# Windowed cross-attention with residual, then a sparsely routed expert feed-forward layer

A Trainium2 kernel in raw Bass, and a series of changes to it. Each change is traced through the code, then its result is given.

The kernel runs three phases: normalisation and the Q, K and V projections into DRAM scratch, windowed attention with the output projection, and a routed expert layer. In each phase every engine walks the same list of steps and executes its own kinds, so an order between engines exists only where a semaphore is awaited. In the attention phase a unit is one head of one 128-query tile, 128 units per batch. PE writes scores to PSUM, the vector engine masks them, ACT exponentiates, GpSimd normalises, PE transposes, and a later step multiplies by V. The tail of batch `b - 1` and its output projection run inside the walk of batch `b`, and `done(b, per_batch, number)` turns a step number into a running count above a `CREDIT` of 64.

## The inputs

The reference program's inputs, by name, type and shape:

~~~text
x: float32 [8, 1024, 512]
ctx_1024: float32 [8, 1024, 512]
L0_xattn_Wq: float32 [512, 512]
L0_xattn_bq: float32 [512]
L0_xattn_Wk: float32 [512, 512]
L0_xattn_bk: float32 [512]
L0_xattn_Wv: float32 [512, 512]
L0_xattn_bv: float32 [512]
L0_xattn_Wo: float32 [512, 512]
L0_xattn_bo: float32 [512]
L0_ffn_expert_sel: float32 [16, 512]
L0_ffn_keys: float32 [16, 512, 128]
L0_ffn_values: float32 [16, 128, 512]
L0_ffn_route_scale: float32 [1]
~~~

## The kernel

This version passes the check below. Parts that the changes do not touch are left out, as marked.

~~~python
from contextlib import ExitStack
import concourse.bass as bass
from concourse import mybir
ALU = mybir.AluOpType
ACT = mybir.ActivationFunctionType
F32 = mybir.dt.float32
F32R = mybir.dt.float32r
BF16 = mybir.dt.bfloat16
AX_X = mybir.AxisListType.X
P = 128
B, SEQ, D = 8, 1024, 512
HEADS, DK = 16, 32
C = D // P
NT = SEQ // P
HG = P // DK
TILES = C * NT
GROUP = NT * HG
UNITS = C * GROUP
HALF = SEQ // 2
NE, TOPK = 16, 4
BLK = 512
NB = B * SEQ // BLK
TB = BLK // P
EPS = 1e-5
SCALE = 1.0 / float(DK) ** 0.5
MASKED = -1e30
BIG = 3e38
CREDIT = 64
LAG = 6
RING = 8
NSM = 4
NQT = 4
NBANK = 8
NSTAGE = 4
PRODUCTS = ((0, 0), (0, 1), (1, 0))
LOAD_QK = 16 * 6
LOAD_IN = 16 * 2
class Steps:
    def __init__(self, items):
        self.items = items
        self.total = {}
        self.ordinal = {}
        self.seen = {}
        for it in items:
            self.seen[it] = dict(self.total)
# ... lines 46 to 57 left out
def project_steps(par, prepare_next, load_next):
# ... lines 59 to 66 left out
    for n, job in enumerate(jobs):
        for it in at.pop(n, []) + [("job", *job)]:
            items.append(it)
            if it[0] == "job":
                for earlier in waiting:
                    items += leave(earlier)
                waiting = [it[1:]]
    assert not at
    return items + leave(waiting[0])
def first_project_steps():
    items = [("load", 0), ("load", 1)]
# ... lines 78 to 82 left out
def attention_steps(mine, after, ahead):
    at = {}
    def put(slot, *steps):
        at.setdefault(slot, []).extend(steps)
    def exists(n):
        return mine if n >= 0 else after
    if mine:
        if not after:
            put(-1, ("load_qk", 0), ("load_v", 0))
        for g in range(C if ahead else C - 1):
            put(g * GROUP, ("load_qk", g + 1))
            put(g * GROUP + 12, ("load_v", g + 1))
        put(UNITS - 36, ("o_move",))
    if after:
        put(0, ("load_res", 0), ("load_res", 1))
        put(5, ("res_bias", 0))
        put(9, ("res_bias", 1))
        for t in range(NT):
            s0 = 12 + 9 * t
            for third in range(3):
                put(s0 + third, ("out", t, third))
            put(s0 + 3, ("out_evac", t), ("store", t))
            if t + 2 < NT:
                put(s0 + 3, ("load_res", t + 2))
                put(s0 + 11, ("res_bias", t + 2))
    items = []
    for s in range(-1, UNITS):
        if s >= 0:
            if mine:
                items += [("score", s)]
            if s % 2 and exists(s - 3):
                items += [("invert", (s - 3) // 2), ("norm", s - 3), ("norm", s - 2)]
            if exists(s - LAG):
                items += [("turn", s - LAG)]
            u = s - LAG - 2
            if u % HG == HG - 1 and exists(u):
                tile = u // HG
                t = tile % NT
                items += [("pv", k) for k in ([tile - 1] if t else []) + ([tile] if t == NT - 1 else [])]
            u = s - LAG - 4
            if u % HG == HG - 1 and exists(u):
                g, t = divmod(u // HG, NT)
                if t in (NT // 2 + 1, NT - 1):
                    items += [("o_evac", g, 0 if t == NT // 2 + 1 else 1)]
        items += at.pop(s, [])
    assert not at
    return items
def prepare(par, t):
    return [("ln3_stats", par, t), ("ln3_rstd", par, t), ("ln3_apply", par, t)]
ROUTE = ("logits", "logits_evac", "logits_turn", "sigmoid", "choose", "weigh", "gates_turn", "gates_evac")
def block_steps(par, last):
    at = {}
    if not last:
# ... lines 136 to 155 left out
def build_kernel(nc, x, ctx_in, wq, bq, wk, bk, wv, bv, wo, bo, sel, keys, values, route_scale, out):
    xf = x.rearrange("b s d -> (b s) d")
    cf = ctx_in.rearrange("b s d -> (b s) d")
    outf = out.rearrange("b s d -> (b s) d")
    x2f = nc.dram_tensor("x2_scratch", (B * SEQ, D), F32, kind="Internal").ap()
    qk_scratch = {q: nc.dram_tensor(f"{q}_scratch", (2, D, B * SEQ), F32, kind="Internal").ap() for q in "qk"}
    v_scratch = nc.dram_tensor("v_scratch", (B * SEQ, D), F32, kind="Internal").ap()
    with ExitStack() as whole:
        def sem(name):
            return whole.enter_context(nc.semaphore(name))
        psum = [whole.enter_context(nc.psum_tensor(f"bank{i}", [P, 512], F32)) for i in range(8)]
        def wait_alone(eng, semaphore, value):
            eng.wait_ge(semaphore, value)
            if not isinstance(value, int) and eng.engine in waited:
                eng.sem_inc(waited[eng.engine], 1)
        def rounds_of(first, steady, final, count):
            def rounds(eng, walk):
                def before(b):
                    return lambda k: b * steady.total.get(k, 0) + first.total.get(k, 0)
                walk(first, Count(first, lambda k: 0), 0, True)
# ... lines 176 to 217 left out
        ident = whole.enter_context(nc.sbuf_tensor("ident", [P, P], F32))
        ident_bf = whole.enter_context(nc.sbuf_tensor("ident_bf", [P, P], BF16))
        pick = whole.enter_context(nc.sbuf_tensor("pick", [P, NE], BF16))
        half_neg = whole.enter_context(nc.sbuf_tensor("half_neg", [P, 1], F32))
        scale_col = whole.enter_context(nc.sbuf_tensor("scale_col", [P, 1], F32))
        with ExitStack() as attention:
            wo_w = [attention.enter_context(nc.sbuf_tensor(f"wo_{n}", [P, C, D], F32R)) for n in ("hi", "lo")]
            bias_o = attention.enter_context(nc.sbuf_tensor("bias_o", [P, D], F32))
            window = attention.enter_context(nc.sbuf_tensor("window", [P, 3 * P], F32))
            with ExitStack() as phase1:
                def sb(name, shape, dt=F32):
                    return phase1.enter_context(nc.sbuf_tensor(name, shape, dt))
# ... lines 230 to 233 left out
                with nc.sbuf_tensor("w_raw", [P, 4, C, D], F32) as w_raw, nc.Block() as block:
                    @block.sync
                    def _(sp):
                        for n, src in enumerate((wq, wk, wv, wo)):
                            sp.dma_start(w_raw[:, n], src.rearrange("(c p) n -> p c n", p=P)).then_inc(got_weight, 16)
                        for n, src in (("q", bq), ("k", bk)):
                            sp.dma_start(bias[n][:], src.rearrange("(c p) -> p c", p=P),
# ... lines 241 to 246 left out
                    def _(act):
                        act.wait_ge(got_weight, 64)
                        for n, name in enumerate("qkvo"):
                            act.copy(w[name][0][:], w_raw[:, n]).then_inc(weight_hi, 1)
                    @block.vector
                    def _(dve):
# ... lines 253 to 257 left out
                    def _(pool):
# ... lines 259 to 262 left out
                        pool.memset(pick[:], 0.0).then_inc(pool_own, 1)
                        pool.memset(window[:], 0.0).then_inc(pool_own, 1)
                        pool.memset(half_neg[:], -0.5)
                        pool.wait_ge(pool_own, 4)
# ... lines 267 to 301 left out
                with nc.Block() as block:
                    @block.sync
                    def _(sp):
                        def walk(steps, n, b, is_first):
                            base = b * (2 * BLK) if isinstance(b, int) else sp.snap(b * (2 * BLK))
                            for it in steps.items:
                                kind, args = it[0], it[1:]
                                if kind == "load":
                                    par = args[0]
                                    at = base + par * BLK + (0 if is_first else 2 * BLK)
                                    if not is_first:
                                        wait_alone(sp, xn_ready, n.ahead("ln_apply", it))
                                        wait_alone(sp, job_full, n.ahead("job", it))
                                    for dst, src in ((x_in, xf), (c_in, cf)):
                                        sp.dma_start(dst[par][:], src[bass.ds(at, BLK), :].rearrange(
                                            "(t p) d -> p t d", p=P)).then_inc(got_in[par], 16)
                                elif kind == "store" and args[0] == "qk":
                                    _, par, g, q = args
                                    _, slot = qk_slot(par, g, q)
                                    wait_alone(sp, job_free, n.upto(("evac", *args)))
                                    sp.dma_start(qk_scratch[q][:, g * P:g * P + P, bass.ds(base + par * BLK, BLK)
                                                               ].rearrange("a p n -> p a n"),
                                                 qk_stage[:, slot].bitcast(F32)).then_inc(qk_stored[slot], 16)
                                elif kind == "store":
                                    _, par, t = args
                                    wait_alone(sp, job_free, n.upto(("evac", *args)))
                                    sp.dma_start(v_scratch[bass.ds(base + (par * BLK + t * P), P), :],
                                                 v_stage[:, t % 2, :]).then_inc(v_stored[t % 2], 16)
# ... lines 330 to 336 left out
                        def walk(steps, n, b, is_first):
                            for it in steps.items:
                                if it[0] == "ln_rstd":
                                    _, par, t = it
                                    wait_alone(pool, stats_done, n.upto(("ln_stats", par, t)))
                                    pool.tensor_tensor(ln_rs[:, t % 2, :], ln_mv[:, t % 2, 1:2], half_neg[:],
                                                       ALU.pow).then_inc(rstd_done, 1)
                        rounds1(pool, walk)
                    @block.scalar
                    def _(act):
                        def walk(steps, n, b, is_first):
                            for it in steps.items:
                                kind, args = it[0], it[1:]
                                if kind != "round":
                                    continue
                                bank = job_bank(n, args)
                                if args[0] == "qk":
                                    _, par, g, q = args
                                    number, slot = qk_slot(par, g, q)
                                    act.wait_ge(qk_stored[slot], b * (16 * 4 * C // NSTAGE)
                                                + (CREDIT + 16 * (number // NSTAGE)))
                                    act.wait_ge(job_full, n.upto(("job", *args)))
                                    act.activation(qk_stage[:, slot, 0, :], bank[:], ACT.Identity,
                                                   bias=bias[q][:, g:g + 1]).then_inc(job_hi, 1)
                                else:
                                    what, par, t = args
                                    dst = (x_t if what == "tx" else c_t)[par][0]
                                    act.wait_ge(job_full, n.upto(("job", *args)))
                                    act.copy(dst[:, :, t * P:t * P + P],
                                             bank[:].rearrange("p (c n) -> p c n", c=C)).then_inc(job_hi, 1)
                        rounds1(act, walk)
                    @block.vector
# ... lines 369 to 417 left out
                    def _(pe):
                        def walk(steps, n, b, is_first):
                            for it in steps.items:
                                kind, args = it[0], it[1:]
                                if kind == "settle":
                                    pe.wait_ge(job_free, CREDIT + 2 * TB)
                                if kind != "job":
                                    continue
                                bank = job_bank(n, args)
                                pe.wait_ge(job_free, n.before("evac") + (CREDIT + n.steps.ordinal[it] - NBANK))
                                if args[0] == "tx":
                                    _, par, t = args
                                    pe.wait_ge(xn_ready, n.upto(("ln_apply", par, t)))
                                    for c in range(C):
                                        last = pe.transpose(bank[:, c * P:c * P + P],
                                                            x_norm[:, t % 2, c * P:c * P + P], ident[:])
                                elif args[0] == "tc":
                                    _, par, t = args
                                    if t == 0:
                                        pe.wait_ge(got_in[par], b * LOAD_IN + (
                                            LOAD_IN if is_first or par else 2 * LOAD_IN))
                                    for c in range(C):
                                        last = pe.transpose(bank[:, c * P:c * P + P],
                                                            c_in[par][:, t, c * P:c * P + P], ident[:])
                                elif args[0] == "qk":
                                    _, par, g, q = args
                                    src = (x_t if q == "q" else c_t)[par]
                                    if g == 0 and q == "q":
                                        pe.wait_ge(job_free, n.ahead("evac", it, behind_turns))
                                    for m, (c, a, s) in enumerate([(c, a, s) for c in range(C) for a, s in PRODUCTS]):
                                        last = pe.matmul(bank[:], w[q][a][:, c, g * P:g * P + P], src[s][:, c, :],
                                                         start=(m == 0), stop=(m == 3 * C - 1))
                                else:
                                    _, par, t = args
                                    for m, (c, s, a) in enumerate([(c, s, a) for c in range(C) for s, a in PRODUCTS]):
                                        last = pe.matmul(bank[:], c_t[par][s][:, c, t * P:t * P + P],
                                                         w["v"][a][:, c, :], start=(m == 0), stop=(m == 3 * C - 1))
                                last.then_inc(job_full, 1)
                        rounds1(pe, walk)
            with ExitStack() as phase2:
                def sb(name, shape, dt=F32):
                    return phase2.enter_context(nc.sbuf_tensor(name, shape, dt))
                stack = {q: [sb(f"stack_{q}{i}", [P, HG, SEQ], F32R) for i in range(2)] for q in "qk"}
                v_group = [sb(f"v_group{i}", [P, NT, P]) for i in range(2)]
                neg_scores = sb("neg_scores", [P, NSM, 3 * P])
                neg_max, row_sum, row_inv = sb("neg_max", [P, RING]), sb("row_sum", [P, RING]), sb("row_inv", [P, RING])
                probs = sb("probs", [P, RING, 3 * P])
                probs_t = sb("probs_t", [P, NQT, HG, 3 * P])
                o_t = [sb(f"o_t_{n}", [P, C, SEQ], F32R) for n in ("hi", "lo")]
                o_new = [sb(f"o_new_{n}", [P, 2, SEQ], F32R) for n in ("hi", "lo")]
                res = sb("res", [P, 2, D])
                score_bank, turn_bank, o_bank, out_bank = psum[0:2], psum[2:4], psum[4:6], psum[6:8]
                def rounds2(eng, walk):
                    walk(attention_steps(True, False, True), 0)
                    with eng.Fori(1, B - 1) as b:
                        walk(attention_steps(True, True, True), b)
                    walk(attention_steps(True, True, False), B - 1)
                    walk(attention_steps(False, True, False), B)
                def done(b, per_batch, number):
                    return b * per_batch + (CREDIT + number + 1)
                def keys_of(t):
                    return (P if t == 0 else 0), (2 * P if t == NT - 1 else 3 * P)
                def unit(u):
                    tile, h = divmod(u, HG)
                    g, t = divmod(tile, NT)
                    return g, t, h
                def move_turned(eng, u, b):
                    g, t, h = unit(u)
                    lo, hi = keys_of(t)
                    wait_alone(eng, pv_done, done(b, TILES, u // HG - NQT + 1))
                    wait_alone(eng, transposed, done(b, UNITS, u))
                    dst = probs_t[:, t % NQT, h, lo:hi]
                    if u % 2 == 0:
                        eng.copy(dst, turn_bank[0][:, lo:hi]).then_inc(pt_by_act, 1)
                    else:
                        eng.tensor_copy(dst, turn_bank[1][:, lo:hi]).then_inc(pt_by_dve, 1)
                def o_place(part, g, half):
                    g %= C
                    cols = slice(half * HALF, half * HALF + HALF)
                    return o_new[part][:, g, cols] if g < 2 else o_t[part][:, g, cols]
                with nc.Block() as block:
                    @block.sync
                    def _(sp):
                        def walk(items, b):
                            here = b * SEQ if isinstance(b, int) else sp.snap(b * SEQ)
                            for it in items:
                                kind, args = it[0], it[1:]
                                if kind == "load_qk":
                                    g = args[0]
                                    token = here + SEQ * (g // C)
                                    wait_alone(sp, scores, done(b, UNITS, (g - 1) * GROUP - 1))
                                    f0 = g % C * P
                                    for q, parts_of in (("q", (0, 0, 1)), ("k", (0, 1, 0))):
# ... lines 511 to 515 left out
                                elif kind == "load_v":
                                    g = args[0]
                                    token = here + SEQ * (g // C)
                                    wait_alone(sp, pv_done, done(b, TILES, (g - 1) * NT - 1))
                                    f0 = g % C * P
                                    sp.dma_start(v_group[g % 2][:], v_scratch[bass.ds(token, SEQ), f0:f0 + P
                                                                              ].rearrange("(t p) d -> p t d", p=P)
                                                 ).then_inc(got_v[g % 2], 16)
                                elif kind == "o_move":
                                    wait_alone(sp, o_free, done(b, 2 * C, 3))
                                    wait_alone(sp, out_full, done(b, NT, -1))
                                    for part in range(2):
                                        sp.dma_start(o_t[part][:, 0:2, :].bitcast(F32),
# ... lines 529 to 534 left out
                                elif kind == "store":
                                    t = args[0]
                                    wait_alone(sp, out_free, done(b, NT, t - NT))
                                    sp.dma_start(x2f[bass.ds(here + (t * P - SEQ), P), :],
                                                 res[:, t % 2, :]).then_inc(stored[t % 2], 16)
                        rounds2(sp, walk)
                        for s in stored:
                            sp.wait_ge(s, CREDIT + 8 * NT * B)
                    @block.gpsimd
                    def _(pool):
                        def walk(items, b):
                            for it in items:
                                kind, args = it[0], it[1:]
                                if kind == "norm":
                                    u = args[0]
                                    g, t, h = unit(u)
                                    lo, hi = keys_of(t)
                                    p = probs[:, u % RING, lo:hi]
                                    wait_alone(pool, inverted, done(b, UNITS // 2, u // 2))
                                    pool.tensor_scalar(p, p, row_inv[:, u % RING:u % RING + 1], 1.0,
                                                       ALU.mult, ALU.mult).then_inc(normed, 1)
                                elif kind == "res_bias":
                                    t = args[0]
                                    wait_alone(pool, got_res[t % 2], b * (8 * NT) + (16 * (t // 2 + 1) - 8 * NT))
                                    pool.tensor_tensor(res[:, t % 2, :], res[:, t % 2, :], bias_o[:],
                                                       ALU.add).then_inc(res_ready, 1)
                        rounds2(pool, walk)
                    @block.scalar
                    def _(act):
                        def walk(items, b):
                            for it in items:
                                kind, args = it[0], it[1:]
                                if kind == "score":
                                    u = args[0]
                                    g, t, h = unit(u)
                                    lo, hi = keys_of(t)
                                    act.wait_ge(transposed, done(b, UNITS, u - RING))
                                    act.wait_ge(masked, done(b, UNITS, u))
                                    act.activation(probs[:, u % RING, lo:hi], neg_scores[:, u % NSM, lo:hi], ACT.Exp,
                                                   bias=neg_max[:, u % RING:u % RING + 1], scale=-1.0,
                                                   accum_out=row_sum[:, u % RING:u % RING + 1]).then_inc(exped, 1)
                                elif kind == "turn" and args[0] % 2 == 0:
                                    move_turned(act, args[0], b)
                                elif kind == "o_evac":
                                    g, half = args
                                    if g not in (0, 1):
                                        act.wait_ge(out_full, done(b, NT, -1 if g > 0 else -1 - NT))
                                    elif not (isinstance(b, int) and b == 0):
                                        act.wait_ge(o_moved, b * 32)
                                    act.wait_ge(pv_done, done(b, TILES, g * NT + (NT // 2 if half == 0 else NT - 1)))
                                    act.copy(o_place(0, g, half), o_bank[half][:]).then_inc(o_hi, 1)
                        rounds2(act, walk)
                    @block.vector
                    def _(dve):
                        def walk(items, b):
                            for it in items:
                                kind, args = it[0], it[1:]
                                if kind == "score":
                                    u = args[0]
                                    g, t, h = unit(u)
                                    lo, hi = keys_of(t)
                                    wait_alone(dve, exped, done(b, UNITS, u - NSM))
                                    wait_alone(dve, scores, done(b, UNITS, u))
                                    dve.tensor_tensor_reduce(out=neg_scores[:, u % NSM, lo:hi],
                                                             in0=score_bank[u % 2][:, lo:hi], in1=window[:, lo:hi],
                                                             scale=-SCALE, scalar=BIG, op0=ALU.add, op1=ALU.min,
                                                             accum_out=neg_max[:, u % RING:u % RING + 1]
                                                             ).then_inc(masked, 1)
                                elif kind == "invert":
                                    u = 2 * args[0]
                                    wait_alone(dve, normed, done(b, UNITS, u + 1 - RING))
                                    wait_alone(dve, exped, done(b, UNITS, u + 1))
                                    dve.reciprocal(row_inv[:, u % RING:u % RING + 2],
                                                   row_sum[:, u % RING:u % RING + 2]).then_inc(inverted, 1)
                                elif kind == "turn" and args[0] % 2 == 1:
                                    move_turned(dve, args[0], b)
                                elif kind == "o_evac":
                                    g, half = args
                                    wait_alone(dve, o_hi, done(b, 2 * C, 2 * g + half))
                                    dve.tensor_tensor(o_place(1, g, half), o_bank[half][:],
                                                      o_place(0, g, half).bitcast(F32),
                                                      ALU.subtract).then_inc(o_free, 1)
                                elif kind == "out_evac":
                                    t = args[0]
                                    wait_alone(dve, res_ready, done(b, NT, t - NT))
                                    wait_alone(dve, out_full, done(b, NT, t - NT))
                                    dve.tensor_tensor(res[:, t % 2, :], out_bank[t % 2][:], res[:, t % 2, :],
                                                      ALU.add).then_inc(out_free, 1)
                        rounds2(dve, walk)
                    @block.tensor
                    def _(pe):
                        def walk(items, b):
                            for it in items:
                                kind, args = it[0], it[1:]
                                if kind == "score":
                                    u = args[0]
                                    g, t, h = unit(u)
                                    lo, hi = keys_of(t)
                                    if u % GROUP == 0:
                                        pe.wait_ge(got_qk[g % 2], b * (LOAD_QK * C // 2) + LOAD_QK * (g // 2 + 1))
                                    pe.wait_ge(masked, done(b, UNITS, u - 2))
                                    pe.matmul(score_bank[u % 2][:, lo:hi],
                                              stack["q"][g % 2][0:3 * DK, h, t * P:t * P + P],
                                              stack["k"][g % 2][0:3 * DK, h, (t - 1) * P + lo:(t - 1) * P + hi],
                                              start=True, stop=True).then_inc(scores, 1)
                                elif kind == "turn":
                                    u = args[0]
                                    g, t, h = unit(u)
                                    lo, hi = keys_of(t)
                                    moved = pt_by_act if u % 2 == 0 else pt_by_dve
                                    pe.wait_ge(moved, done(b, UNITS // 2, u // 2 - 1))
                                    pe.wait_ge(normed, done(b, UNITS, u))
                                    for col in range(lo, hi, P):
                                        last = pe.transpose(turn_bank[u % 2][:, col:col + P],
                                                            probs[:, u % RING, col:col + P], ident[:])
                                    last.then_inc(transposed, 1)
                                elif kind == "pv":
                                    g, k = divmod(args[0], NT)
                                    last_tile = g * NT + min(k + 1, NT - 1)
                                    for moved in (pt_by_act, pt_by_dve):
                                        pe.wait_ge(moved, done(b, UNITS // 2, (last_tile + 1) * HG // 2 - 1))
                                    if k == 0 or k == NT // 2 - 1:
                                        half = 0 if k == 0 else 1
                                        pe.wait_ge(o_free, done(b, 2 * C, 2 * g - 2 + half))
                                    if k == 0:
                                        pe.wait_ge(got_v[g % 2], b * (16 * C // 2) + 16 * (g // 2 + 1))
                                    for half in range(2):
# ... lines 662 to 666 left out
                                        for h in range(HG):
                                            pieces = probs_t[:, q0 % NQT:q0 % NQT + q1 - q0, h, :]
                                            first_col = (k - q0 + 1) * P
                                            moving = diagonal(pieces, first_col, q1 - q0)
                                            col = (q0 * P) % HALF
                                            out_cols = o_bank[half][DK * h:DK * h + DK, col:col + (q1 - q0) * P]
                                            last = pe.matmul(out_cols.rearrange("p (q n) -> p q n", n=P),
                                                             v_group[g % 2][:, k, h * DK:(h + 1) * DK], moving,
                                                             start=begins, stop=True, skip_group_check=True)
                                    last.then_inc(pv_done, 1)
                                elif kind == "out":
                                    t, c_third = args
                                    bank = out_bank[t % 2]
                                    if c_third == 0:
                                        pe.wait_ge(o_moved, b * 32)
                                        pe.wait_ge(o_free, done(b, 2 * C, t // (NT // 2) - 2))
                                        pe.wait_ge(out_free, done(b, NT, t - NT - 2))
                                    products = [(c, a, v) for c in range(C) for a, v in PRODUCTS]
                                    for m in range(c_third * C, c_third * C + C):
                                        c, a, v = products[m]
                                        last = pe.matmul(bank[:], o_t[a][:, c, t * P:t * P + P], wo_w[v][:, c, :],
                                                         start=(m == 0), stop=(m == 3 * C - 1))
                                    if c_third == 2:
                                        last.then_inc(out_full, 1)
                        def diagonal(pieces, first_col, count):
                            ap = pieces[:, :, first_col:first_col + P]
                            if count == 1:
                                return ap
                            steps_ = [list(d) for d in ap.ap]
                            steps_[1][0] -= P
                            return bass.AP(tensor=ap.tensor, offset=ap.offset, ap=steps_)
                        rounds2(pe, walk)
        with ExitStack() as phase3:
            def sb(name, shape, dt=F32):
                return phase3.enter_context(nc.sbuf_tensor(name, shape, dt))
# ... lines 702 to 704 left out
            with nc.sbuf_tensor("w_stage", [P, 2, 2048], F32) as w_stage, \
                    nc.sbuf_tensor("sel_raw", [NE, D], F32) as sel_raw:
# ... lines 707 to 713 left out
                with nc.Block() as block:
                    @block.sync
                    def _(sp):
                        sp.dma_start(sel_raw[:], sel).then_inc(got_weight, 16)
                        for n, (what, e) in enumerate(loads):
# ... lines 719 to 724 left out
                            else:
                                src = values[e:e + per_load].rearrange("e h n -> h e n")
                                dst = dst.rearrange("p (e n) -> p e n", n=D)
                            sp.dma_start(dst, src).then_inc(got_stage[n % 2], 16)
                    @block.scalar
                    def _(act):
                        for n in range(len(loads)):
                            act.wait_ge(got_stage[n % 2], 16 * (n // 2 + 1))
                            act.copy(target(n, 0), w_stage[:, n % 2, :]).then_inc(split_hi, 1)
                    @block.vector
                    def _(dve):
# ... lines 736 to 749 left out
                    def _(pe):
                        pe.wait_ge(got_weight, 80)
                        for c in range(C):
                            last = pe.transpose(psum[0][:, c * NE:c * NE + NE], sel_raw[:, c * P:c * P + P],
                                                ident[0:NE, 0:NE])
                        last.then_inc(sel_turned, 1)
            x2 = [sb(f"x2_{par}", [P, TB, D]) for par in range(2)]
            x2_norm = sb("x2_norm", [P, 2, D])
# ... lines 758 to 772 left out
            ROUTE_OWN = 12 + TB * 3
# ... lines 774 to 777 left out
            with nc.Block() as block:
                @block.sync
                def _(sp):
                    def walk(steps, n, b, is_first):
                        base = b * (2 * BLK) if isinstance(b, int) else sp.snap(b * (2 * BLK))
                        for it in steps.items:
                            kind, args = it[0], it[1:]
                            if kind == "load_x2":
                                par = args[0]
                                at = base if is_first else base + (BLK if par else 2 * BLK)
                                wait_alone(sp, out_stored[par], b * (16 * TB) + (CREDIT + (0 if is_first or par else 16 * TB)))
                                sp.dma_start(x2[par][:], x2f[bass.ds(at, BLK), :].rearrange("(t p) d -> p t d", p=P)
                                             ).then_inc(got_x2[par], 16)
                            elif kind == "final":
                                par, t = args
                                wait_alone(sp, finals, n.upto(it))
                                sp.dma_start(outf[bass.ds(base + (par * BLK + t * P), P), :],
                                             x2[par][:, t, :]).then_inc(out_stored[par], 16)
# ... lines 796 to 800 left out
                    def walk(steps, n, b, is_first):
                        for it in steps.items:
                            if it[0] == "ln3_rstd":
                                _, par, t = it
                                wait_alone(pool, stats3, n.upto(("ln3_stats", par, t)))
                                pool.tensor_tensor(rs2[:, t % 2, :], mv2[:, t % 2, 1:2], half_neg[:],
                                                   ALU.pow).then_inc(rstd3, 1)
                    rounds3(pool, walk)
                @block.scalar
                def _(act):
                    def walk(steps, n, b, is_first):
                        for it in steps.items:
                            kind, args = it[0], it[1:]
                            if kind == "gate":
                                par, e = args
                                act.wait_ge(gated, n.before("hidden") + (CREDIT + n.steps.ordinal[it] - 2))
                                act.wait_ge(gate_full, n.upto(it))
                                act.copy(gate_sb[:, e % 2, :], gate_bank[:]).then_inc(gate_ready, 1)
                            elif kind == "hidden":
                                par, e = args
                                act.wait_ge(value_done, n.ahead("value", it))
                                act.wait_ge(gated, n.upto(it))
                                act.copy(gated_w[0][:, e % 2, :], gated_f[:, e % 2, :]).then_inc(gated_hi, 1)
                            elif kind == "turn2_evac":
                                par, t = args
                                act.wait_ge(turned2, n.upto(("turn2", par, t)))
                                act.copy(x2_t[par][0][:, :, t * P:t * P + P],
                                         misc_bank[:].rearrange("p (c n) -> p c n", c=C)).then_inc(x2t_hi, 1)
                            elif kind == "sigmoid":
                                act.wait_ge(logits_tok, n.upto(("logits_turn", args[0])))
                                act.activation(exps[:].rearrange("p t e -> p (t e)"), misc_bank[:, 0:TB * NE],
                                               ACT.Exp, scale=-1.0).then_inc(router_exp, 1)
# ... lines 833 to 926 left out
                def _(pe):
                    def walk(steps, n, b, is_first):
                        for it in steps.items:
# ... lines 930 to 937 left out
                            elif kind == "hidden":
# ... lines 939 to 942 left out
                                for m, (c, a, m_x) in enumerate([(c, a, m_x) for c in range(C) for a, m_x in PRODUCTS]):
                                    last = pe.matmul(hidden_bank[e % 2][:], keys_w[a][:, e, c, :],
                                                     x2_t[par][m_x][:, c, :], start=(m == 0), stop=(m == 3 * C - 1))
                                last.then_inc(hidden_full, 1)
                            elif kind == "value":
                                par, e = args
                                pe.wait_ge(gated_hi, n.ahead("value", it) + 1)
                                pe.wait_ge(gated_lo, n.ahead("value", it) + 1)
                                for t in range(TB):
                                    if e == 0:
                                        pe.wait_ge(finals, n.ahead("final", it, TB - 1 - t))
                                    for m, (a, v) in enumerate(PRODUCTS):
                                        last = pe.matmul(out_bank[t][:], gated_w[a][:, e % 2, t * P:t * P + P],
                                                         values_w[v][:, e, :], start=(e == 0 and m == 0),
                                                         stop=(e == NE - 1 and m == 2))
                                last.then_inc(value_done, 1)
                            elif kind == "turn2":
                                par, t = args
# ... lines 961 to 963 left out
                                for c in range(C):
                                    last = pe.transpose(misc_bank[:, c * P:c * P + P],
                                                        x2_norm[:, t % 2, c * P:c * P + P], ident[:])
                                last.then_inc(turned2, 1)
                            elif kind == "logits":
                                par = args[0]
                                pe.wait_ge(x2t_ready, n.ahead("turn2_evac", it))
                                for m, (c, a, m_x) in enumerate([(c, a, m_x) for c in range(C) for a, m_x in PRODUCTS]):
                                    last = pe.matmul(misc_bank[:], sel_w[a][:, c, :], x2_t[par][m_x][:, c, :],
                                                     start=(m == 0), stop=(m == 3 * C - 1))
                                last.then_inc(logits_done, 1)
                            elif kind == "logits_turn":
                                wait_alone(pe, logits_out, n.upto(("logits_evac", args[0])))
                                for t in range(TB):
                                    last = pe.transpose(misc_bank[:, t * NE:t * NE + NE],
                                                        logits_sb[:, t * P:t * P + P], ident[0:NE, 0:NE])
                                last.then_inc(logits_tok, 1)
                            elif kind == "gates_turn":
                                wait_alone(pe, gates_ready, n.upto(("weigh", args[0])))
# ... lines 983 to 987 left out
INPUTS = ["x", "ctx_1024", "L0_xattn_Wq", "L0_xattn_bq", "L0_xattn_Wk", "L0_xattn_bk", "L0_xattn_Wv", "L0_xattn_bv",
          "L0_xattn_Wo", "L0_xattn_bo", "L0_ffn_expert_sel", "L0_ffn_keys", "L0_ffn_values", "L0_ffn_route_scale"]
def kernel(**inputs):
# ... lines 991 to 995 left out
    for name in INPUTS:
        a = np.ascontiguousarray(inputs[name])
        arrays[name + "_dram"] = a
        args.append(nc.dram_tensor(name + "_dram", a.shape, mybir.dt.from_np(a.dtype), kind="ExternalInput").ap())
    args.append(nc.dram_tensor("out_dram", (B, SEQ, D), F32, kind="ExternalOutput").ap())
# ... lines 1001 to 1004 left out
~~~

## The check

Each version is built for the chip and then run in the instruction-level simulator with its race detector on. The run must end, and the outputs must be finite and agree with the reference within bounds. A version can fail by a data race (a PSUM bank conflict among them), a semaphore race, a deadlock, NaN or inf, wrong values, a read of memory that it has not written, or a refusal by the build. The simulator fills memory that was never written with NaN and refuses most reads of bytes that still belong to an earlier tile.

## Change 1, to the kernel above

This one passes the check and is taken as given; some later changes start from it.

~~~diff
--- before.py
+++ after.py
@@ -26,13 +26,15 @@
 MASKED = -1e30
 BIG = 3e38
 CREDIT = 64
-LAG = 6
-RING = 8
+LAG = 8
+RING = 16
 NSM = 4
+NSCORE = 3
 NQT = 4
 NBANK = 8
 NSTAGE = 4
 PRODUCTS = ((0, 0), (0, 1), (1, 0))
+OUT_PIECES = 6
 LOAD_QK = 16 * 6
 LOAD_IN = 16 * 2
 class Steps:
@@ -98,13 +100,13 @@
         put(5, ("res_bias", 0))
         put(9, ("res_bias", 1))
         for t in range(NT):
-            s0 = 12 + 9 * t
-            for third in range(3):
-                put(s0 + third, ("out", t, third))
-            put(s0 + 3, ("out_evac", t), ("store", t))
+            s0 = 6 + 2 * OUT_PIECES * t
+            for piece in range(OUT_PIECES):
+                put(s0 + 2 * piece, ("out", t, piece))
+            put(s0 + 2 * OUT_PIECES, ("out_evac", t), ("store", t))
             if t + 2 < NT:
-                put(s0 + 3, ("load_res", t + 2))
-                put(s0 + 11, ("res_bias", t + 2))
+                put(s0 + 2 * OUT_PIECES, ("load_res", t + 2))
+                put(s0 + 2 * OUT_PIECES + 8, ("res_bias", t + 2))
     items = []
     for s in range(-1, UNITS):
         if s >= 0:
@@ -466,7 +468,7 @@
                 o_t = [sb(f"o_t_{n}", [P, C, SEQ], F32R) for n in ("hi", "lo")]
                 o_new = [sb(f"o_new_{n}", [P, 2, SEQ], F32R) for n in ("hi", "lo")]
                 res = sb("res", [P, 2, D])
-                score_bank, turn_bank, o_bank, out_bank = psum[0:2], psum[2:4], psum[4:6], psum[6:8]
+                score_bank, turn_bank, o_bank, out_bank = psum[0:NSCORE], psum[3:5], psum[5:7], psum[7]
                 def rounds2(eng, walk):
                     walk(attention_steps(True, False, True), 0)
                     with eng.Fori(1, B - 1) as b:
@@ -578,7 +580,8 @@
                                 elif kind == "o_evac":
                                     g, half = args
                                     if g not in (0, 1):
-                                        act.wait_ge(out_full, done(b, NT, -1 if g > 0 else -1 - NT))
+                                        act.wait_ge(out_full, done(b, NT, (half - 1) * (NT // 2) - 1 - (
+                                            0 if g > 0 else NT)))
                                     elif not (isinstance(b, int) and b == 0):
                                         act.wait_ge(o_moved, b * 32)
                                     act.wait_ge(pv_done, done(b, TILES, g * NT + (NT // 2 if half == 0 else NT - 1)))
@@ -596,7 +599,7 @@
                                     wait_alone(dve, exped, done(b, UNITS, u - NSM))
                                     wait_alone(dve, scores, done(b, UNITS, u))
                                     dve.tensor_tensor_reduce(out=neg_scores[:, u % NSM, lo:hi],
-                                                             in0=score_bank[u % 2][:, lo:hi], in1=window[:, lo:hi],
+                                                             in0=score_bank[u % NSCORE][:, lo:hi], in1=window[:, lo:hi],
                                                              scale=-SCALE, scalar=BIG, op0=ALU.add, op1=ALU.min,
                                                              accum_out=neg_max[:, u % RING:u % RING + 1]
                                                              ).then_inc(masked, 1)
@@ -618,7 +621,7 @@
                                     t = args[0]
                                     wait_alone(dve, res_ready, done(b, NT, t - NT))
                                     wait_alone(dve, out_full, done(b, NT, t - NT))
-                                    dve.tensor_tensor(res[:, t % 2, :], out_bank[t % 2][:], res[:, t % 2, :],
+                                    dve.tensor_tensor(res[:, t % 2, :], out_bank[:], res[:, t % 2, :],
                                                       ALU.add).then_inc(out_free, 1)
                         rounds2(dve, walk)
                     @block.tensor
@@ -632,8 +635,10 @@
                                     lo, hi = keys_of(t)
                                     if u % GROUP == 0:
                                         pe.wait_ge(got_qk[g % 2], b * (LOAD_QK * C // 2) + LOAD_QK * (g // 2 + 1))
-                                    pe.wait_ge(masked, done(b, UNITS, u - 2))
-                                    pe.matmul(score_bank[u % 2][:, lo:hi],
+                                    earlier = u - NSCORE if u >= NSCORE else (u - UNITS) + (
+                                        UNITS - 1 - u) // NSCORE * NSCORE
+                                    pe.wait_ge(masked, done(b, UNITS, earlier))
+                                    pe.matmul(score_bank[u % NSCORE][:, lo:hi],
                                               stack["q"][g % 2][0:3 * DK, h, t * P:t * P + P],
                                               stack["k"][g % 2][0:3 * DK, h, (t - 1) * P + lo:(t - 1) * P + hi],
                                               start=True, stop=True).then_inc(scores, 1)
@@ -675,18 +680,19 @@
                                                              start=begins, stop=True, skip_group_check=True)
                                     last.then_inc(pv_done, 1)
                                 elif kind == "out":
-                                    t, c_third = args
-                                    bank = out_bank[t % 2]
-                                    if c_third == 0:
+                                    t, piece = args
+                                    bank = out_bank
+                                    if piece == 0:
                                         pe.wait_ge(o_moved, b * 32)
                                         pe.wait_ge(o_free, done(b, 2 * C, t // (NT // 2) - 2))
-                                        pe.wait_ge(out_free, done(b, NT, t - NT - 2))
+                                        pe.wait_ge(out_free, done(b, NT, t - NT - 1))
                                     products = [(c, a, v) for c in range(C) for a, v in PRODUCTS]
-                                    for m in range(c_third * C, c_third * C + C):
+                                    per_piece = 3 * C // OUT_PIECES
+                                    for m in range(piece * per_piece, (piece + 1) * per_piece):
                                         c, a, v = products[m]
                                         last = pe.matmul(bank[:], o_t[a][:, c, t * P:t * P + P], wo_w[v][:, c, :],
                                                          start=(m == 0), stop=(m == 3 * C - 1))
-                                    if c_third == 2:
+                                    if piece == OUT_PIECES - 1:
                                         last.then_inc(out_full, 1)
                         def diagonal(pieces, first_col, count):
                             ap = pieces[:, :, first_col:first_col + P]
~~~

## Change 2, to the kernel above

~~~diff
--- before.py
+++ after.py
@@ -26,13 +26,19 @@
 MASKED = -1e30
 BIG = 3e38
 CREDIT = 64
-LAG = 6
-RING = 8
+LAG = 8
+RING = 16
 NSM = 4
+NBUF = 3
 NQT = 4
 NBANK = 8
 NSTAGE = 4
 PRODUCTS = ((0, 0), (0, 1), (1, 0))
+PV_STEPS = tuple((k, half, LAG + 1 + slot) for k, half, slot in (
+    (0, 0, 8), (1, 0, 12), (2, 0, 16), (3, 0, 20), (4, 0, 24),
+    (3, 1, 27), (4, 1, 28), (5, 1, 30), (6, 1, 32), (7, 1, 34)))
+PV_TOTAL = C * len(PV_STEPS)
+OUT_PIECES = 6
 LOAD_QK = 16 * 6
 LOAD_IN = 16 * 2
 class Steps:
~~~

The change raises LAG to 8 and RING to 16 and adds the constants NBUF, PV_STEPS, PV_TOTAL and OUT_PIECES, which no other code shown uses. Two things are to be checked: whether every `u % RING` slot of `probs`, `neg_max`, `row_sum` and `row_inv` is released before its next write, and whether a batch's later tail still raises `o_free` without blocking the next batch's `out` steps.

With `RING` 16, unit `u` reuses the slot of `u - 16`, and 128 is a multiple of 16, so this carries across batches. ACT writes `probs` and `row_sum` after `act.wait_ge(transposed, done(b, UNITS, u - RING))`. That unit's transposes awaited `normed`, and its scaling awaited `inverted`, so all readers are past. `neg_max` is rewritten once `exped` counts `u - NSM`, beyond `u - 16`. `row_inv` for the pair `u`, `u + 1` is rewritten once `normed` counts `u + 1 - RING`, the old pair's second unit. The turn of `u - 16` stands in slot `u - 8`, so every release precedes its reuse.

`o_evac` stands in slot `u + 12`. Group 3's halves end on units 119 and 127, so they fall in slots 3 and 11 of the next walk, after `pv` tiles 28 and 31 in slots 1 and 9. Of the projections, they await for `g` = -1 only those of the previous walk. `out` tile 0, in slot 12, awaits `o_free` 8b + 63; tile 4, in slot 48, awaits 8b + 64. The tail supplies both counts in earlier slots, so nothing blocks.

Verdict: it passes the check.

Result: the version passed the check.

## Change 3, on top of change 1

~~~diff
--- before.py
+++ after.py
@@ -94,7 +94,7 @@
         for g in range(C if ahead else C - 1):
             put(g * GROUP, ("load_qk", g + 1))
             put(g * GROUP + 12, ("load_v", g + 1))
-        put(UNITS - 36, ("o_move",))
+        put(UNITS - 26, ("o_move",))
     if after:
         put(0, ("load_res", 0), ("load_res", 1))
         put(5, ("res_bias", 0))
@@ -599,7 +599,7 @@
                                     wait_alone(dve, exped, done(b, UNITS, u - NSM))
                                     wait_alone(dve, scores, done(b, UNITS, u))
                                     dve.tensor_tensor_reduce(out=neg_scores[:, u % NSM, lo:hi],
-                                                             in0=score_bank[u % NSCORE][:, lo:hi], in1=window[:, lo:hi],
+                                                             in0=score_bank[u % 2][:, lo:hi], in1=window[:, lo:hi],
                                                              scale=-SCALE, scalar=BIG, op0=ALU.add, op1=ALU.min,
                                                              accum_out=neg_max[:, u % RING:u % RING + 1]
                                                              ).then_inc(masked, 1)
~~~

The change schedules `o_move` ten slots later and makes the vector engine's masking step index `score_bank` by `u % 2`. Two things are to be checked: whether `o_move` at its new slot still runs after all readers of the `o_t` columns it overwrites and before `o_new` is refilled, and whether the masking step reads the bank that the score matmul of the same unit wrote.

`o_move` stands in slot 102, and projection tile 7 issues its last piece in slot 100. Counts order the move: `o_free` at 8b + 68 covers the four evacuations into `o_new`, and `out_full` at 8b + 64 covers all eight projections that read the old `o_t`. The next walk refills `o_new` only after `act.wait_ge(o_moved, b * 32)`. The later slot alters none of these waits, so this place holds.

The score matmul writes `score_bank[u % NSCORE]`, while the mask reads `score_bank[u % 2]`. Units 0 and 1 agree. Unit 2's scores go to bank 2, but its mask reads bank 0, having awaited `scores` for unit 2. Unit 3's matmul writes bank 0 after `masked` for `earlier` = 0 alone. Nothing holds that write behind unit 2's read. The Trainium skill's PSUM page states that two engines in one bank and quadrant collide without arbitration, so this is a race a chip suffers too. Unit 2 also masks unit 0's scores; those wrong values are judged only in finished outputs, after the racing access is flagged.

Verdict: it fails with a data race.

Result: the version failed with a data race.

~~~text
PsumBankConflict: PSUM bank conflict (core 0): PE WRITE(bank0) and the earlier DVE READ(bank0) both use PSUM bank 0, partitions 0-31, and nothing orders them: the earlier instruction is DVE instruction #585 and engine PE is only synchronized with DVE instructions through #582. Two engines may not access one 2048-byte PSUM bank within the same 32-partition quadrant at the same time, reads included and whether or not their bytes overlap (here partitions 0-127 on DVE and 0-127 on PE): the bank is one single-ported RAM per partition and the hardware does not arbitrate. On trn2 the NEFF runs to completion and NRT reports TRAINIUM_NC_ERROR_TYPE_PSUM_COLLISION (NRT_EXEC_COMPLETED_WITH_ERR, code 1004), a colliding read can return corrupted data and a colliding Activation or DVE write is mostly dropped; measured for every pairing of a PE write, an Activation read or write and a DVE read or write in one block, clean across quadrants and across banks. Order the two with a semaphore wait, or put them on different banks. (neuron-cc's scheduler fences such pairs, in a pass concourse does not run; Tile serializes the accesses to each PSUM bank.)
[cut]
~~~

## Change 4, on top of change 1

~~~diff
--- before.py
+++ after.py
@@ -29,7 +29,7 @@
 LAG = 8
 RING = 16
 NSM = 4
-NSCORE = 3
+NBUF = 3
 NQT = 4
 NBANK = 8
 NSTAGE = 4
@@ -94,7 +94,7 @@
         for g in range(C if ahead else C - 1):
             put(g * GROUP, ("load_qk", g + 1))
             put(g * GROUP + 12, ("load_v", g + 1))
-        put(UNITS - 36, ("o_move",))
+        put(UNITS - 26, ("o_move",))
     if after:
         put(0, ("load_res", 0), ("load_res", 1))
         put(5, ("res_bias", 0))
@@ -165,7 +165,8 @@
     with ExitStack() as whole:
         def sem(name):
             return whole.enter_context(nc.semaphore(name))
-        psum = [whole.enter_context(nc.psum_tensor(f"bank{i}", [P, 512], F32)) for i in range(8)]
+        all_banks = whole.enter_context(nc.psum_tensor("all_banks", [P, 8, 512], F32))
+        psum = [all_banks[:, i, :] for i in range(8)]
         def wait_alone(eng, semaphore, value):
             eng.wait_ge(semaphore, value)
             if not isinstance(value, int) and eng.engine in waited:
@@ -468,7 +469,7 @@
                 o_t = [sb(f"o_t_{n}", [P, C, SEQ], F32R) for n in ("hi", "lo")]
                 o_new = [sb(f"o_new_{n}", [P, 2, SEQ], F32R) for n in ("hi", "lo")]
                 res = sb("res", [P, 2, D])
-                score_bank, turn_bank, o_bank, out_bank = psum[0:NSCORE], psum[3:5], psum[5:7], psum[7]
+                score_bank, turn_bank, o_bank, out_bank = psum[0:NBUF], psum[3:5], psum[5:7], psum[7]
                 def rounds2(eng, walk):
                     walk(attention_steps(True, False, True), 0)
                     with eng.Fori(1, B - 1) as b:
@@ -483,16 +484,26 @@
                     tile, h = divmod(u, HG)
                     g, t = divmod(tile, NT)
                     return g, t, h
+                def ring_slot(u):
+                    return u % UNITS % NBUF
+                def earlier_in_ring(u):
+                    return next(e for e in range(u - 1, u - 2 * NBUF, -1) if ring_slot(e) == ring_slot(u))
+                def turn_place(u, first, last):
+                    if ring_slot(u) < NBUF - 1:
+                        bank = turn_bank[ring_slot(u)]
+                        return bank[:, 0:3 * P].rearrange("p (c n) -> p c n", n=P)[:, first:last, :]
+                    return all_banks[:, first:last, 3 * P:4 * P]
                 def move_turned(eng, u, b):
                     g, t, h = unit(u)
                     lo, hi = keys_of(t)
                     wait_alone(eng, pv_done, done(b, TILES, u // HG - NQT + 1))
                     wait_alone(eng, transposed, done(b, UNITS, u))
-                    dst = probs_t[:, t % NQT, h, lo:hi]
+                    dst = probs_t[:, t % NQT, h, lo:hi].rearrange("p (c n) -> p c n", n=P)
+                    src = turn_place(u, lo // P, hi // P)
                     if u % 2 == 0:
-                        eng.copy(dst, turn_bank[0][:, lo:hi]).then_inc(pt_by_act, 1)
+                        eng.copy(dst, src).then_inc(pt_by_act, 1)
                     else:
-                        eng.tensor_copy(dst, turn_bank[1][:, lo:hi]).then_inc(pt_by_dve, 1)
+                        eng.tensor_copy(dst, src).then_inc(pt_by_dve, 1)
                 def o_place(part, g, half):
                     g %= C
                     cols = slice(half * HALF, half * HALF + HALF)
@@ -599,7 +610,7 @@
                                     wait_alone(dve, exped, done(b, UNITS, u - NSM))
                                     wait_alone(dve, scores, done(b, UNITS, u))
                                     dve.tensor_tensor_reduce(out=neg_scores[:, u % NSM, lo:hi],
-                                                             in0=score_bank[u % NSCORE][:, lo:hi], in1=window[:, lo:hi],
+                                                             in0=score_bank[u % NBUF][:, lo:hi], in1=window[:, lo:hi],
                                                              scale=-SCALE, scalar=BIG, op0=ALU.add, op1=ALU.min,
                                                              accum_out=neg_max[:, u % RING:u % RING + 1]
                                                              ).then_inc(masked, 1)
@@ -635,10 +646,8 @@
                                     lo, hi = keys_of(t)
                                     if u % GROUP == 0:
                                         pe.wait_ge(got_qk[g % 2], b * (LOAD_QK * C // 2) + LOAD_QK * (g // 2 + 1))
-                                    earlier = u - NSCORE if u >= NSCORE else (u - UNITS) + (
-                                        UNITS - 1 - u) // NSCORE * NSCORE
-                                    pe.wait_ge(masked, done(b, UNITS, earlier))
-                                    pe.matmul(score_bank[u % NSCORE][:, lo:hi],
+                                    pe.wait_ge(masked, done(b, UNITS, earlier_in_ring(u)))
+                                    pe.matmul(score_bank[u % NBUF][:, lo:hi],
                                               stack["q"][g % 2][0:3 * DK, h, t * P:t * P + P],
                                               stack["k"][g % 2][0:3 * DK, h, (t - 1) * P + lo:(t - 1) * P + hi],
                                               start=True, stop=True).then_inc(scores, 1)
@@ -646,11 +655,12 @@
                                     u = args[0]
                                     g, t, h = unit(u)
                                     lo, hi = keys_of(t)
-                                    moved = pt_by_act if u % 2 == 0 else pt_by_dve
-                                    pe.wait_ge(moved, done(b, UNITS // 2, u // 2 - 1))
+                                    earlier = earlier_in_ring(u)
+                                    moved = pt_by_act if earlier % 2 == 0 else pt_by_dve
+                                    pe.wait_ge(moved, done(b, UNITS // 2, earlier // 2))
                                     pe.wait_ge(normed, done(b, UNITS, u))
                                     for col in range(lo, hi, P):
-                                        last = pe.transpose(turn_bank[u % 2][:, col:col + P],
+                                        last = pe.transpose(turn_place(u, col // P, col // P + 1)[:, 0, :],
                                                             probs[:, u % RING, col:col + P], ident[:])
                                     last.then_inc(transposed, 1)
                                 elif kind == "pv":
~~~

The change makes PSUM one tensor, `all_banks`, rotates transposes through three places, the third in the score banks' last columns, and delays `o_move`. Two things are to be checked: whether transposes in columns `3 * P:4 * P` and scores sharing those banks leave each other's data intact, and whether `earlier_in_ring` and the chosen `pt_by_act` or `pt_by_dve` count prove the place empty, across batches too.

A score occupies columns up to 384 of bank `u % NBUF`; a third-place transpose writes columns 384-511 of banks 0-2, so the bytes are disjoint. The banks are shared, though. Unit 2 has `ring_slot` 2, and its turn stands in slot 10; its chunk 2 goes to bank 2. Unit 8's scores are also in bank 2. PE issues score 8, turn 0, score 9, turn 1, score 10, turn 2. Score 10 awaits `masked` for unit 7, and turn 2 adds only `normed` for unit 2 and an old move. The mask of unit 8 awaits `scores` for unit 8 and `exped` for unit 4. Its read of bank 2 and the transpose's write there are unordered. By the Trainium skill's PSUM page, disjoint columns of one bank and quadrant still collide, so the race is real on a chip.

`earlier_in_ring` gives `u - 3`, and -2, -1, -3 for units 0, 1, 2; `earlier // 2` counts exactly that unit's move. This place holds between transposes. ACT's move of unit 2 likewise reads bank 2 unordered against score 11, but it follows the transposes already racing.

Verdict: it fails with a data race.

Result: the version failed with a data race.

~~~text
PsumBankConflict: PSUM bank conflict (core 0): DVE READ(all_banks) and the earlier PE WRITE(all_banks) both use PSUM bank 2, partitions 0-31, and nothing orders them: the earlier instruction is PE instruction #2833 and engine DVE is only synchronized with PE instructions through #2825. Two engines may not access one 2048-byte PSUM bank within the same 32-partition quadrant at the same time, reads included and whether or not their bytes overlap (here partitions 0-127 on PE and 0-127 on DVE): the bank is one single-ported RAM per partition and the hardware does not arbitrate. On trn2 the NEFF runs to completion and NRT reports TRAINIUM_NC_ERROR_TYPE_PSUM_COLLISION (NRT_EXEC_COMPLETED_WITH_ERR, code 1004), a colliding read can return corrupted data and a colliding Activation or DVE write is mostly dropped; measured for every pairing of a PE write, an Activation read or write and a DVE read or write in one block, clean across quadrants and across banks. Order the two with a semaphore wait, or put them on different banks. (neuron-cc's scheduler fences such pairs, in a pass concourse does not run; Tile serializes the accesses to each PSUM bank.)
[cut]
~~~

## Change 5, on top of change 1

~~~diff
--- before.py
+++ after.py
@@ -94,7 +94,7 @@
         for g in range(C if ahead else C - 1):
             put(g * GROUP, ("load_qk", g + 1))
             put(g * GROUP + 12, ("load_v", g + 1))
-        put(UNITS - 36, ("o_move",))
+        put(UNITS - 26, ("o_move",))
     if after:
         put(0, ("load_res", 0), ("load_res", 1))
         put(5, ("res_bias", 0))
@@ -635,10 +635,8 @@
                                     lo, hi = keys_of(t)
                                     if u % GROUP == 0:
                                         pe.wait_ge(got_qk[g % 2], b * (LOAD_QK * C // 2) + LOAD_QK * (g // 2 + 1))
-                                    earlier = u - NSCORE if u >= NSCORE else (u - UNITS) + (
-                                        UNITS - 1 - u) // NSCORE * NSCORE
-                                    pe.wait_ge(masked, done(b, UNITS, earlier))
-                                    pe.matmul(score_bank[u % NSCORE][:, lo:hi],
+                                    pe.wait_ge(masked, done(b, UNITS, u - 2))
+                                    pe.matmul(score_bank[u % 2][:, lo:hi],
                                               stack["q"][g % 2][0:3 * DK, h, t * P:t * P + P],
                                               stack["k"][g % 2][0:3 * DK, h, (t - 1) * P + lo:(t - 1) * P + hi],
                                               start=True, stop=True).then_inc(scores, 1)
~~~

The change schedules `o_move` ten slots later and makes the score matmul write `score_bank[u % 2]` after waiting on `masked` for unit `u - 2`. Two things are to be checked: whether the bank written for each unit is the one that `tensor_tensor_reduce` reads for it, and whether `o_move` at its new slot keeps its order against the accesses to `o_t` and `o_new`.

The score matmul writes `score_bank[u % 2]`, while `tensor_tensor_reduce` reads `score_bank[u % NSCORE]`. Units 0 and 1 agree on banks 0 and 1. Unit 2 is written to bank 0 and masked from bank 2. Unit 3 is written to bank 1 and masked from bank 0, once `scores` counts unit 3. Unit 4's matmul writes bank 0 after `pe.wait_ge(masked, done(b, UNITS, u - 2))`, which counts no further than unit 2. Nothing orders that write after unit 3's read of bank 0. The Trainium skill's PSUM page states that such a pair in one bank and quadrant is not arbitrated, so the race harms a chip as well. Unit 2's mask also misses its own scores, but wrong values are judged in the finished outputs, and the racing access is met before them.

`o_move` stands in slot 102, after tile 7's last piece in slot 100. It awaits `o_free` 8b + 68, the four `o_new` evacuations, and `out_full` 8b + 64, all eight readers of `o_t`. The next refill of `o_new` awaits `o_moved`. That place holds; the bank indices break the version.

Verdict: it fails with a data race.

Result: the version failed with a data race.

~~~text
PsumBankConflict: PSUM bank conflict (core 0): PE WRITE(bank0) and the earlier DVE READ(bank0) both use PSUM bank 0, partitions 0-31, and nothing orders them: the earlier instruction is DVE instruction #587 and engine PE is only synchronized with DVE instructions through #586. Two engines may not access one 2048-byte PSUM bank within the same 32-partition quadrant at the same time, reads included and whether or not their bytes overlap (here partitions 0-127 on DVE and 0-127 on PE): the bank is one single-ported RAM per partition and the hardware does not arbitrate. On trn2 the NEFF runs to completion and NRT reports TRAINIUM_NC_ERROR_TYPE_PSUM_COLLISION (NRT_EXEC_COMPLETED_WITH_ERR, code 1004), a colliding read can return corrupted data and a colliding Activation or DVE write is mostly dropped; measured for every pairing of a PE write, an Activation read or write and a DVE read or write in one block, clean across quadrants and across banks. Order the two with a semaphore wait, or put them on different banks. (neuron-cc's scheduler fences such pairs, in a pass concourse does not run; Tile serializes the accesses to each PSUM bank.)
[cut]
~~~
